# A change to a kernel

A Trainium2 kernel in raw Bass. Each change is traced through the code before it is run; then its result is given, and at the end why.

## The inputs

From the reference program:

~~~python
kernel_name = 'mk_seq_postln_d1_jaxref_r4_a7640d'
_drawn_inputs = setup_inputs
def setup_inputs(seed: int=0):
    np.random.seed(seed)
    _w = jnp.asarray
    def _L0_attn_setup():
        import jax, jax.numpy as jnp
        import numpy as np
        B, S, D, H = (2, 512, 512, 16)
        HD = D // H
        key = jax.random.key(seed)
        kx, kq, kk, kv, ko = jax.random.split(key, 5)
        scale = 1.0 / np.sqrt(D)
        return {'x': jax.random.normal(kx, (B, S, D), dtype=jnp.float32), 'wq': jax.random.normal(kq, (D, D), dtype=jnp.float32) * scale, 'wk': jax.random.normal(kk, (D, D), dtype=jnp.float32) * scale, 'wv': jax.random.normal(kv, (D, D), dtype=jnp.float32) * scale, 'wo': jax.random.normal(ko, (D, D), dtype=jnp.float32) * scale}
    _L0_attn_in = _L0_attn_setup()
    def _L0_ffn_setup():
        import jax, jax.numpy as jnp
        import numpy as np
        RANK = 64
        SCALING = 1.0 / RANK
        TEMPERATURE = 1.0
        key = jax.random.key(seed)
        k_x, k_a, k_b, k_w = jax.random.split(key, 4)
        B_, S, D = (4, 512, 512)
        E, R, O = (8, RANK, 512)
        x = jax.random.normal(k_x, (B_, S, D), dtype=jnp.float32)
        A = jax.random.normal(k_a, (E, R, D), dtype=jnp.float32) * (1.0 / np.sqrt(D))
        Bw = jax.random.normal(k_b, (E, O, R), dtype=jnp.float32) * 0.02
        Wr = jax.random.normal(k_w, (E, D), dtype=jnp.float32) * (1.0 / np.sqrt(D))
        br = jnp.zeros((E,), dtype=jnp.float32)
        return {'x': x, 'A': A, 'B': Bw, 'Wr': Wr, 'br': br}
    _L0_ffn_in = _L0_ffn_setup()
    _d = {'L0_attn_x': _L0_attn_in['x'], 'L0_attn_wq': _L0_attn_in['wq'], 'L0_attn_wk': _L0_attn_in['wk'], 'L0_attn_wv': _L0_attn_in['wv'], 'L0_attn_wo': _L0_attn_in['wo'], 'L0_ffn_A': _L0_ffn_in['A'], 'L0_ffn_B': _L0_ffn_in['B'], 'L0_ffn_Wr': _L0_ffn_in['Wr'], 'L0_ffn_br': _L0_ffn_in['br']}
    _x0 = _d['L0_attn_x']
    _d['L0_attn_x'] = jax.random.normal(jax.random.fold_in(jax.random.key(seed), 1), (4, 1024, 512), dtype=_x0.dtype)
    del _x0
    return _d
def setup_inputs(seed=0):
    import zlib
    import numpy as np
    out = dict(_drawn_inputs(seed))
    spreads = {'L0_ffn_br': (0.0, 0.8)}
    factors = {'L0_ffn_A': 8.0, 'L0_ffn_B': 8.0, 'L0_ffn_Wr': 8.0}
    for name, (base, spread) in spreads.items():
        noise = np.random.default_rng([zlib.crc32(name.encode()), seed]).standard_normal(out[name].shape)
        drawn = base * np.exp(spread * noise) if base else spread * noise
        out[name] = jnp.asarray(drawn.astype(out[name].dtype))
    for name, factor in factors.items():
        out[name] = (out[name] * factor).astype(out[name].dtype)
    return out
~~~

## The kernel

This version passes the check below. Parts that the changes do not touch are left out, as marked.

~~~python
from contextlib import ExitStack
import concourse.bass as bass
from concourse import mybir
class Batch:
    def __init__(self, loop, offset=0):
        self.loop, self.offset = loop, offset
        self.first = type(loop) is int and loop + offset == 0
    def __add__(self, n):
        return Batch(self.loop, self.offset + n)
    def __sub__(self, n):
        return Batch(self.loop, self.offset - n)
    def count(self, a_batch, n):
        return self.loop * a_batch + (self.offset * a_batch + n)
def build_attention_lora_moe_block(nc, xT, x, wqT, wkT, wvT, woT, aT, bT, wrT, br, out):
    f32, f32r = mybir.dt.float32, mybir.dt.float32r
    ALU, ACT, AX = mybir.AluOpType, mybir.ActivationFunctionType, mybir.AxisListType
    D, TOK = xT.shape
    B, S, _ = x.shape
    E = br.shape[1]
    R = aT.shape[1] // E
    HD = 32
    H = D // HD
    KT = D // 128
    QC = S // 512
    KB = S // 128
    PAIRS = H // 2
    QUADS = H // 4
    UNITS = 2 * KB
    SCORES = UNITS * QC
    MAXES = 2 * KB * QC
    ADDS = UNITS - 2
    KS = 3 * HD + 2
    NP, NSC, NMX = 6, 2, 3
    HALF = KB // 2
    START = 1
    EPS, SCALING = 1e-5, 1.0 / R
    STACK_INCS = 6 * 16
    K_HI, K_LO, Q_HI, Q_LO = range(4)
    first, final = Batch(0), Batch(B - 1)
    ctx = ExitStack()
    with ctx:
        def sb(name, shape, dt=f32):
            return ctx.enter_context(nc.sbuf_tensor(name, shape, dt))
        def ps(name, shape):
            return ctx.enter_context(nc.psum_tensor(name, shape, f32))
        def sem(name):
            return ctx.enter_context(nc.semaphore(name))
        wq_s, wk_s, wv_s, wo_s = (sb(n, [128, KT, D]) for n in ("wq_s", "wk_s", "wv_s", "wo_s"))
# ... lines 49 to 53 left out
        V = sb("V", [128, KB, D])
        P = sb("P", [128, NP, S])
        Psum = sb("Psum", [128, 2, S])
        attT = sb("attT", [128, KT, S])
# ... lines 58 to 74 left out
        pv, den, w = ps("pv", [128, 512]), ps("den", [128, 512]), ps("w", [128, 512])
        const_ready, ident_zero, x_loaded = sem("const_ready"), sem("ident_zero"), sem("x_loaded")
        w_loaded = {n: sem(f"{n}_loaded") for n in ("wq", "wk", "wv", "tail_w")}
        qk_ready, hi_done, lo_done = sem("qk_ready"), sem("hi_done"), sem("lo_done")
        v_ready, v_done = sem("v_ready"), sem("v_done")
        stack_free, stack_loaded = sem("stack_free"), [sem(f"stack_loaded{i}") for i in range(2)]
        m_loaded = sem("m_loaded")
        mx_ready, mx_done, comb_done = sem("mx_ready"), sem("mx_done"), sem("comb_done")
        mt_ready, mrow_done = sem("mt_ready"), sem("mrow_done")
        sc_ready, exp_done, pv_done, pv_copied = sem("sc_ready"), sem("exp_done"), sem("pv_done"), sem("pv_copied")
        add_done, den_done, den_copied = sem("add_done"), sem("den_done"), sem("den_copied")
        rden_done, norm_done = sem("rden_done"), sem("norm_done")
        r_loaded, o_ready, o_read = sem("r_loaded"), sem("o_ready"), sem("o_read")
        stats_done, mv_done, ve_done, rstd_done = sem("stats_done"), sem("mv_done"), sem("ve_done"), sem("rstd_done")
        y_done, t1_ready, yT_done, h_ready = sem("y_done"), sem("t1_ready"), sem("yT_done"), sem("h_ready")
        nlmax_done, lexp_done, gate_step, hm_done = sem("nlmax_done"), sem("lexp_done"), sem("gate_step"), sem("hm_done")
        t2_ready, hmT_done, z_ready, z_read = sem("t2_ready"), sem("hmT_done"), sem("z_ready"), sem("z_read")
        out_done, out_stored = sem("out_done"), [sem(f"out_stored{i}") for i in range(2)]
        MAX_FIRST, MAX_LAST, MAX_T = 3, 13, 14
        DEN_AT, REC_AT = 3, (14, 15)
        SPLIT = 6
        LAST_Z = 9
        QK_SLOTS = {0: 1, 2: 2, 4: 3, 6: 0}
        def tail_pieces():
            pieces = []
            for t in range(KB):
                pieces += [("t1", t), ("h", t)] + ([("z", t - 1)] if t else []) + [("t2", t)]
            return pieces + [("z", KB - 1)]
        def plan(tail, v_there):
            at = {(p, MAX_T): ("max_t", None) for p in range(PAIRS)}
            for p in QK_SLOTS:
                for n in range(4):
                    at[p, {0: 4 + n, 6: 7 + 2 * n}.get(p, 4 + 3 * n)] = ("qk", n)
            for kb, k in enumerate((4, 6, 8, 11, 13, 15)):
                at[7, k] = ("v", kb)
            if not v_there:
                at[0, 0], at[0, 2] = ("v", 6), ("v", 7)
            if tail:
                for t in range(KB):
                    at[1, 1 + 2 * t] = ("o", t)
                pieces = tail_pieces()
                weight = {"t1": 1, "h": 5, "z": 4, "t2": 1}
                total = sum(weight[kind] for kind, _ in pieces)
                spots = [(p, k) for p in range(2, SPLIT) for k in range(UNITS)
                         if (p, k) <= (SPLIT - 1, LAST_Z) and (p, k) not in at]
                placed, spent = 0, 0
                for n, spot in enumerate(spots):
                    if placed < len(pieces) and spent * (len(spots) - 1) <= total * n:
                        at[spot] = pieces[placed]
                        spent += weight[pieces[placed][0]]
                        placed += 1
                assert placed == len(pieces)
            return at
        def position(spot):
            return UNITS * spot[0] + spot[1]
        PLAN = {flags: plan(*flags) for flags in ((True, False), (False, True))}
        LN_STATS, LN_APPLY = {}, {}
        for spot, (kind, t) in PLAN[True, False].items():
            if kind in ("o", "z") and t % HALF == HALF - 1:
# ... lines 134 to 137 left out
        def after(b, p):
            return (b, p + 1) if p + 1 < PAIRS else (b + 1, 0)
        def before(b, p):
            return (b, p - 1) if p else (b - 1, PAIRS - 1)
        def max_items(at, p, k):
            time = [5 if at.get((p, step), ("", 0))[0] in ("qk", "v", "o", "h", "z") else 2
                    for step in range(MAX_FIRST, MAX_LAST + 1)]
            if not MAX_FIRST <= k <= MAX_LAST:
                return range(0)
            until = [round(MAXES * sum(time[:n]) / sum(time)) for n in (k - MAX_FIRST, k - MAX_FIRST + 1)]
            return range(*until)
        def stacks_there(b, q):
            return stack_loaded[q % 2], b.count(PAIRS // 2 * STACK_INCS, (q // 2 + 1) * STACK_INCS)
        def adds_until(unit):
            p, k = divmod(unit, UNITS)
            return ADDS * p + (k + 1 if k < 2 else k - 1)
        CONSTS = 3 + 3 + E
        GATE_STEPS = 4 + 1
        LAST_BANK = {"t1": mx[0], "h": mx[2], "t2": mx[1], "z": sc[1]}
        def o_bank(t):
            return (w, sc[0])[t % 2]
        def rotate(count, buffers, shifted):
# ... lines 160 to 163 left out
        BUFFER, BUFFER_BEFORE = rotate(PAIRS * UNITS, NP, [2, 3])
        BANK, BANK_BEFORE = rotate(PAIRS * SCORES, NSC, [])
        MAX_BANK, MAX_BANK_BEFORE = rotate(PAIRS * MAXES, NMX, [1])
        def fresh(engine, loop):
            copy = engine.alloc_register()
            engine.reg_mov(copy, loop)
            return engine.snap(copy, donate=True)
        def start(engine, *semaphores):
            for s in semaphores:
                engine.sem_inc(s, START)
# ... lines 174 to 191 left out
            def rows(tensor, b, t, n):
                return tensor.rearrange("b s d -> (b s) d")[bass.ds(b.count(S, 128 * t), 128 * n), :] \
                    .rearrange("(t p) d -> p t d", p=128)
# ... lines 195 to 198 left out
            def slot(b, p, tail, more):
                if more or p + 1 < PAIRS:
                    load_stacks(*after(b, p))
                if p == SPLIT and more:
                    sp.wait_ge(qk_ready, b.count(4 * QUADS, 4 * QUADS + START))
                    sp.dma_start(xT_s[:, :, :], xT_v[:, :, bass.ds(b.count(S, S), S)]).then_inc(x_loaded, 16)
                if p == 7:
                    for stored in out_stored:
                        sp.wait_ge(stored, b.count(16, 16))
                    sp.dma_start(r[:, :, :], rows(x, b, 0, KB)).then_inc(r_loaded, 16)
                if more or p + 1 < PAIRS:
                    load_max(*after(b, p))
                if p == SPLIT - 1 and tail:
                    store(b - 1, 0)
                    store(b - 1, 1)
# ... lines 214 to 233 left out
        def _(pool):
            start(pool, add_done, ve_done, rstd_done)
            pool.dma_start(wk_s[:, :, :], wkT.rearrange("(k p) n -> p k n", p=128)).then_inc(w_loaded["wk"], 16)
            pool.dma_start(wv_s[:, :, :], wvT.rearrange("(k p) n -> p k n", p=128)).then_inc(w_loaded["wv"], 16)
            for s, d in ((wo_s, woT), (a_s, aT), (b_s, bT), (wr_s, wrT)):
                pool.dma_start(s[:, :, :], d.rearrange("(k p) n -> p k n", p=128)).then_inc(w_loaded["tail_w"], 16)
            pool.dma_start(br_s[:, :], br).then_inc(w_loaded["tail_w"], 16)
            pool.memset(ident[:, :], 0.0).then_inc(ident_zero, 1)
            pool.wait_ge(ident_zero, 1)
            pool.affine_select(out=ident[:, :], in_=ident[:, :], compare_op=ALU.not_equal, fill=1.0,
                               base=0, pattern=[[-1, 128]], channel_multiplier=1).then_inc(const_ready, 1)
            pool.memset(mhalf[:, :], -0.5).then_inc(const_ready, 1)
            pool.memset(eps_s[:, :], EPS).then_inc(const_ready, 1)
            pool.wait_ge(const_ready, CONSTS)
            def add(b, p, k):
                unit = UNITS * p + k
                pool.wait_ge(exp_done, b.count(PAIRS * SCORES, QC * (unit + 1) + START))
                if k < 4:
                    pool.wait_ge(den_done, b.count(PAIRS, p + START))
                    so_far = P[:, BUFFER[unit - 2], :]
                else:
                    pool.wait_ge(add_done, b.count(PAIRS * ADDS, ADDS * p + k - 3 + START))
                    so_far = Psum[:, k % 2, :]
                pool.tensor_tensor(Psum[:, k % 2, :], so_far, P[:, BUFFER[unit], :], ALU.add).then_inc(add_done, 1)
            def reciprocal_deviation(b, n, half):
                at = b.count(4, 2 * n + half + 1 + START)
                tiles = slice(HALF * half, HALF * half + HALF)
                pool.wait_ge(mv_done, at)
                pool.tensor_tensor(ve[:, :], mv[:, tiles, 1], eps_s[:, :], ALU.add).then_inc(ve_done, 1)
                pool.wait_ge(ve_done, at)
                pool.tensor_tensor(rstd[:, tiles], ve[:, :], mhalf[:, :], ALU.pow).then_inc(rstd_done, 1)
            def slot(b, p, tail):
                for k in range(UNITS):
                    if k >= 2:
                        add(b, p, k)
                    if tail and (p, k) in LN_STATS:
                        reciprocal_deviation(b - 1, *LN_STATS[p, k])
# ... lines 271 to 284 left out
        def _(pe):
            reader = {}
            def take(bank, semaphore, value):
                if bank.name in reader:
                    pe.wait_ge(*reader[bank.name])
                reader[bank.name] = (semaphore, value + START)
            def qk(b, g, n, bank, between=None):
                ws, c = (wq_s, wk_s)[n // 2], n % 2
                if n == 0:
                    pe.wait_ge(x_loaded, b.count(16, 16))
                take(bank, lo_done, b.count(4 * QUADS, 4 * g + n + 1))
                for kt in range(KT):
                    done = pe.matmul(bank[:, :], ws[:, kt, 128 * g:128 * g + 128], xT_s[:, kt, 512 * c:512 * c + 512],
                                     start=(kt == 0), stop=(kt == KT - 1))
                    if between and kt < KT - 1:
                        between()
                done.then_inc(qk_ready, 1)
            def v(b, kb, bank, between=None):
                take(bank, v_done, b.count(KB, kb + 1))
                for kt in range(KT):
                    done = pe.matmul(bank[:, :], xT_s[:, kt, 128 * kb:128 * kb + 128], wv_s[:, kt, :],
                                     start=(kt == 0), stop=(kt == KT - 1))
                    if between and kt < KT - 1:
                        between()
                done.then_inc(v_ready, 1)
            def max_item(b, q, m):
                i, qb, c = m // (KB * QC), m // QC % KB, m % QC
                at = MAXES * q + m
                if m == 0:
                    pe.wait_ge(*stacks_there(b, q))
                if not (b.first and at < NMX):
                    pe.wait_ge(mx_done, b.count(PAIRS * MAXES, MAX_BANK_BEFORE[at] + 1 + START))
                pe.matmul(mx[MAX_BANK[at]][:, :], stacks[0:3 * HD, q % 2, 1, i, 128 * qb:128 * qb + 128],
                          stacks[0:3 * HD, q % 2, 0, i, 512 * c:512 * c + 512], start=True, stop=True).then_inc(mx_ready, 1)
            def max_t(b, q, bank):
                pe.wait_ge(comb_done, b.count(3 * PAIRS, 3 * q + 3 + START))
                take(bank, mrow_done, b.count(PAIRS, q + 1))
                pe.transpose(bank[0:32, 0:128], nm[:, :, :].rearrange("p a c -> p (a c)").bitcast(f32),
                             ident[:, :]).then_inc(mt_ready, 1)
            def score(b, p, k, c):
                kb, i = k // 2, k % 2
                u = SCORES * p + QC * k + c
                if k == 0 and c == 0:
                    pe.wait_ge(*stacks_there(b, p))
                    pe.wait_ge(m_loaded, b.count(PAIRS * 32, 32 * p + 32))
                if not (b.first and u < NSC):
                    pe.wait_ge(exp_done, b.count(PAIRS * SCORES, BANK_BEFORE[u] + 1 + START))
                pe.matmul(sc[BANK[u]][:, :], stacks[0:KS, p % 2, 0, i, 128 * kb:128 * kb + 128],
                          stacks[0:KS, p % 2, 1, i, 512 * c:512 * c + 512], start=True, stop=True).then_inc(sc_ready, 1)
            def out_block(b, p, kb):
                pe.wait_ge(exp_done, b.count(PAIRS * SCORES, QC * (UNITS * p + 2 * kb + 2) + START))
                if p == 0:
                    pe.wait_ge(v_done, b.count(KB, kb + 1 + START))
                if kb == 0 and not (b.first and p == 0):
                    pe.wait_ge(pv_copied, b.count(PAIRS, p + START))
                for c in range(QC):
                    for i in range(2):
                        at = HD * (2 * c + i)
                        h = 2 * p + i
                        done = pe.matmul(pv[at:at + HD, :], V[:, kb, HD * h:HD * h + HD],
                                         P[:, BUFFER[UNITS * p + 2 * kb + i], 512 * c:512 * c + 512],
                                         start=(kb == 0), stop=(kb == KB - 1))
                done.then_inc(pv_done, 1)
            def denominators(b, p):
                pe.wait_ge(add_done, b.count(PAIRS * ADDS, ADDS * (p + 1) + START))
                if not (b.first and p == 0):
                    pe.wait_ge(den_copied, b.count(PAIRS, p + START))
                take(den, den_copied, b.count(PAIRS, p + 1))
                for c in range(QC):
                    for i in range(2):
                        at = HD * (2 * c + i)
                        done = pe.matmul(den[at:at + HD, :], ones[:, :], Psum[:, i, 512 * c:512 * c + 512],
                                         start=True, stop=True)
                done.then_inc(den_done, 1)
            def o(b, t, bank, between=None):
                if t == 0:
                    pe.wait_ge(norm_done, b.count(2 * PAIRS, 2 * PAIRS + START))
                take(bank, o_read, b.count(KB, t + 1))
                for kt in range(KT):
                    done = pe.matmul(bank[:, :], attT[:, kt, 128 * t:128 * t + 128], wo_s[:, kt, :],
                                     start=(kt == 0), stop=(kt == KT - 1))
                    if between and kt < KT - 1:
                        between()
                done.then_inc(o_ready, 1)
            def t1(b, t, bank, between=None):
                take(bank, yT_done, b.count(KB, t + 1))
                pe.wait_ge(y_done, b.count(KB, t + 1 + START))
                for kt in range(KT):
                    done = pe.transpose(bank[:, 128 * kt:128 * kt + 128], r[:, t, 128 * kt:128 * kt + 128], ident[:, :])
                done.then_inc(t1_ready, 1)
            def h(b, t, bank, between=None):
                pe.wait_ge(yT_done, b.count(KB, t + 1 + START))
                take(den, hm_done, b.count(KB, t + 1))
# ... lines 378 to 381 left out
                for kt in range(KT):
                    done = pe.matmul(bank[:, :], yT[:, 128 * kt:128 * kt + 128], a_s[:, kt, :],
                                     start=(kt == 0), stop=(kt == KT - 1))
                    if between and kt < KT - 1:
                        between()
                done.then_inc(h_ready, 1)
            def t2(b, t, bank, between=None):
                take(bank, hmT_done, b.count(KB, t + 1))
                pe.wait_ge(hm_done, b.count(KB, t + 1 + START))
                for kt in range(KT):
                    done = pe.transpose(bank[:, 128 * kt:128 * kt + 128], hm[:, 128 * kt:128 * kt + 128], ident[:, :])
                done.then_inc(t2_ready, 1)
            def z(b, t, bank, between=None):
                pe.wait_ge(hmT_done, b.count(KB, t + 1 + START))
                take(bank, z_read, b.count(KB, t + 1))
                for kt in range(KT):
                    done = pe.matmul(bank[:, :], hmT[:, 128 * kt:128 * kt + 128], b_s[:, kt, :],
                                     start=(kt == 0), stop=(kt == KT - 1))
                    if between and kt < KT - 1:
                        between()
                done.then_inc(z_ready, 1)
            def slot(b, p, tail, v_there, more):
                at = PLAN[tail, v_there]
                for k in range(UNITS):
                    maxima = iter(max_items(at, p, k) if more or p + 1 < PAIRS else ())
                    def between():
                        for m in maxima:
                            max_item(*after(b, p), m)
                            return
                    score(b, p, k, 0)
                    between()
                    score(b, p, k, 1)
                    between()
                    if k == 1 and not (v_there and p == 0):
                        out_block(*before(b, p), KB - 1)
                    if k % 2 == 1 and k >= 3:
                        out_block(b, p, (k - 3) // 2)
                    if k == DEN_AT and not (v_there and p == 0):
                        denominators(*before(b, p))
                    kind, n = at.get((p, k), (None, None))
                    if kind == "max_t" and (more or p + 1 < PAIRS):
                        max_t(*after(b, p), w)
                    elif kind == "qk" and (more or p < 6):
                        qk(b + (p == 6), QK_SLOTS[p], n, w, between)
                    elif kind == "v" and (more or p == 0):
                        v(b + (p == 7), n, w, between)
                    elif kind in ("o", "t1", "h", "t2", "z"):
                        {"o": o, "t1": t1, "h": h, "t2": t2, "z": z}[kind](b - 1, n, w, between)
                    for m in maxima:
                        max_item(*after(b, p), m)
            start(pe, qk_ready, v_ready, mx_ready, mt_ready, sc_ready, pv_done, den_done, o_ready, t1_ready, h_ready,
                  t2_ready, z_ready)
            pe.wait_ge(const_ready, CONSTS)
            pe.wait_ge(w_loaded["wq"], 16)
            pe.wait_ge(w_loaded["wk"], 16)
            for n in range(4):
                qk(first, 0, n, (w, pv)[n % 2])
            pe.wait_ge(w_loaded["wv"], 16)
            for kb in range(KB):
                v(first, kb, (w, pv)[kb % 2])
                for m in range(4 * kb, 4 * kb + 4):
                    max_item(first, 0, m)
            max_t(first, 0, w)
            pe.wait_ge(v_done, KB + START)
            for p in range(SPLIT):
                slot(first, p, False, True, True)
            pe.wait_ge(w_loaded["tail_w"], 16 * 5)
# ... lines 449 to 461 left out
            denominators(final, PAIRS - 1)
            pe.wait_ge(exp_done, B * PAIRS * SCORES + START)
            pe.wait_ge(mx_done, B * PAIRS * MAXES + START)
            for t in range(KB):
                o(final, t, o_bank(t))
            for kind, t in tail_pieces():
                {"t1": t1, "h": h, "t2": t2, "z": z}[kind](final, t, LAST_BANK[kind])
        @block.scalar
        def _(act):
            start(act, hi_done, v_done, mrow_done, exp_done, pv_copied, den_copied, yT_done, lexp_done, hmT_done, stack_free)
            act.dma_start(wq_s[:, :, :], wqT.rearrange("(k p) n -> p k n", p=128)).then_inc(w_loaded["wq"], 16)
            def hi_part(b, g, n, bank):
                act.wait_ge(qk_ready, b.count(4 * QUADS, 4 * g + n + 1 + START))
                if n == 0 and not (b.first and g == 0):
                    for back in (1, 2):
                        act.wait_ge(*(stacks_there(b, 2 * g - back) if g else stacks_there(b - 1, PAIRS - back)))
                act.activation(parts[:, (Q_HI, K_HI)[n // 2], 512 * (n % 2):512 * (n % 2) + 512], bank[:, :],
                               ACT.Copy).then_inc(hi_done, 1)
            def copy_v(b, kb, bank):
                act.wait_ge(v_ready, b.count(KB, kb + 1 + START))
                if not (b.first):
                    act.wait_ge(pv_done, b.count(PAIRS * KB, -KB + kb + 1 + START))
                act.activation(V[:, kb, :], bank[:, :], ACT.Copy).then_inc(v_done, 1)
            def copy_max(b, q, bank):
                act.wait_ge(mt_ready, b.count(PAIRS, q + 1 + START))
                if not (b.first and q == 0):
                    act.wait_ge(m_loaded, b.count(PAIRS * 32, 32 * q))
                act.activation(mrow[:, :], bank[0:32, 0:128], ACT.Copy).then_inc(mrow_done, 1)
            def copy_out(b, p):
                act.wait_ge(pv_done, b.count(PAIRS * KB, KB * p + KB + START))
                act.wait_ge(norm_done, b.count(PAIRS * 2, 2 * p + START))
                act.activation(pv_s[:, :], pv[:, :], ACT.Copy).then_inc(pv_copied, 1)
            def copy_denominators(b, p):
                act.wait_ge(den_done, b.count(PAIRS, p + 1 + START))
                act.wait_ge(norm_done, b.count(PAIRS * 2, 2 * p + START))
                act.activation(rden[:, :], den[:, :], ACT.Copy).then_inc(den_copied, 1)
            def free_stacks(b, q):
                act.wait_ge(lo_done, b.count(4 * QUADS, 4 * (q // 2) + 4 + START))
                act.sem_inc(stack_free, 1)
            def exp(b, p, k):
                unit = UNITS * p + k
                if not (b.first and unit < NP):
                    last, last_b = BUFFER_BEFORE[unit], b
                    if last < 0:
                        last, last_b = last + PAIRS * UNITS, b - 1
                    act.wait_ge(pv_done, last_b.count(PAIRS * KB, last // 2 + 1 + START))
                    act.wait_ge(add_done, last_b.count(PAIRS * ADDS, adds_until(last) + START))
                for c in range(QC):
                    u = QC * unit + c
                    act.wait_ge(sc_ready, b.count(PAIRS * SCORES, u + 1 + START))
                    act.activation(P[:, BUFFER[unit], 512 * c:512 * c + 512], sc[BANK[u]][:, :],
                                   ACT.Exp).then_inc(exp_done, 1)
            def softmax_sum(b, t):
                act.wait_ge(nlmax_done, b.count(KB, t + 1 + START))
                act.activation(lexp[:, :], den[:, 0:E], ACT.Exp, bias=nlmax[:, :],
                               accum_out=lsum[:, :]).then_inc(lexp_done, 1)
            def copy_yT(b, t, bank):
                act.wait_ge(t1_ready, b.count(KB, t + 1 + START))
                act.wait_ge(h_ready, b.count(KB, t + START))
                act.activation(yT[:, :], bank[:, :], ACT.Copy).then_inc(yT_done, 1)
            def copy_hmT(b, t, bank):
                act.wait_ge(t2_ready, b.count(KB, t + 1 + START))
                act.wait_ge(z_ready, b.count(KB, t + START))
                act.activation(hmT[:, :], bank[:, :], ACT.Copy).then_inc(hmT_done, 1)
            def slot(b, p, tail, v_there, more):
                at = PLAN[tail, v_there]
                if more or p + 1 < PAIRS:
                    free_stacks(*after(b, p))
                for k in range(UNITS):
                    exp(b, p, k)
                    if k == 1 and not (v_there and p == 0):
                        copy_out(*before(b, p))
                    if k == DEN_AT and not (v_there and p == 0):
                        copy_denominators(*before(b, p))
                    kind, n = at.get((p, k), (None, None))
                    if kind == "max_t" and (more or p + 1 < PAIRS):
                        copy_max(*after(b, p), w)
                    elif kind == "qk" and (more or p < 6):
                        hi_part(b + (p == 6), QK_SLOTS[p], n, w)
                    elif kind == "v" and (more or p == 0):
                        copy_v(b + (p == 7), n, w)
                    elif kind == "t1":
                        copy_yT(b - 1, n, w)
                    elif kind == "h":
                        softmax_sum(b - 1, n)
                    elif kind == "t2":
                        copy_hmT(b - 1, n, w)
            for n in range(4):
                hi_part(first, 0, n, (w, pv)[n % 2])
            free_stacks(first, 0)
            for kb in range(KB):
                copy_v(first, kb, (w, pv)[kb % 2])
            copy_max(first, 0, w)
            for p in range(SPLIT):
# ... lines 556 to 574 left out
        def _(dve):
            def lo_part(b, g, n, bank):
                hi, lo = ((Q_HI, Q_LO), (K_HI, K_LO))[n // 2]
                cols = slice(512 * (n % 2), 512 * (n % 2) + 512)
                dve.wait_ge(hi_done, b.count(4 * QUADS, 4 * g + n + 1 + START))
                dve.tensor_tensor(parts[:, lo, cols], bank[:, :], parts[:, hi, cols].bitcast(f32),
                                  ALU.subtract).then_inc(lo_done, 1)
            def max_item(b, q, m):
                at = MAXES * q + m
                dve.wait_ge(mx_ready, b.count(PAIRS * MAXES, at + 1 + START))
                dve.tensor_reduce(mxc[:, q % 2, m:m + 1], mx[MAX_BANK[at]][:, :], AX.X, ALU.max).then_inc(mx_done, 1)
                if m == MAXES - 1:
                    n = b.count(3 * PAIRS, 3 * q + START)
                    dve.wait_ge(mx_done, b.count(PAIRS * MAXES, at + 1 + START))
                    dve.tensor_reduce(mm[:, :], mxc[:, q % 2, :].rearrange("p (a c) -> p a c", c=QC), AX.X,
                                      ALU.max).then_inc(comb_done, 1)
                    if not (b.first and q == 0):
                        dve.wait_ge(mt_ready, b.count(PAIRS, q + START))
                    dve.wait_ge(comb_done, n + 1)
                    dve.tensor_scalar(nm[:, 0, :], mm[:, :], -1.0, None, ALU.mult).then_inc(comb_done, 1)
                    dve.wait_ge(comb_done, n + 2)
                    dve.scalar_tensor_tensor(out=nm[:, 1, :], in0=mm[:, :], scalar=-1.0, in1=nm[:, 0, :].bitcast(f32),
                                             op0=ALU.mult, op1=ALU.subtract).then_inc(comb_done, 1)
            def reciprocal_piece(b, p, n):
                dve.wait_ge(den_copied, b.count(PAIRS, p + 1 + START))
                dve.reciprocal(rden[:, 128 * n:128 * n + 128], rden[:, 128 * n:128 * n + 128]).then_inc(rden_done, 1)
            def normalise(b, p):
                dve.wait_ge(rden_done, b.count(PAIRS * 4, 4 * p + 4 + START))
                dve.wait_ge(pv_copied, b.count(PAIRS, p + 1 + START))
                if p == 0:
                    dve.wait_ge(o_ready, b.count(KB, START))
                for c in range(QC):
                    dve.tensor_tensor(attT[64 * (p % 2):64 * (p % 2) + 64, p // 2, 512 * c:512 * c + 512],
                                      pv_s[64 * c:64 * c + 64, :], rden[64 * c:64 * c + 64, :],
                                      ALU.mult).then_inc(norm_done, 1)
            def statistics(b, n, t):
                at = b.count(2 * KB, n * KB + t + 1 + START)
                dve.bn_stats(stats[:, t, :], r[:, t, :]).then_inc(stats_done, 1)
                if t % HALF == HALF - 1:
                    dve.wait_ge(stats_done, at)
                    dve.memset(settle[:, :], 0.0)
                    for tile in range(t - HALF + 1, t + 1):
                        done = dve.bn_aggr(mv[:, tile, :], stats[:, tile, :])
                    done.then_inc(mv_done, 1)
            def residual_attention(b, t, bank):
                if t == 0:
                    dve.wait_ge(r_loaded, b.count(16, 16))
                dve.wait_ge(o_ready, b.count(KB, t + 1 + START))
                dve.tensor_tensor(r[:, t, :], bank[:, :], r[:, t, :], ALU.add).then_inc(o_read, 1)
                dve.wait_ge(o_read, b.count(KB, t + 1 + START))
                statistics(b, 0, t)
            def residual_experts(b, t, bank):
                dve.wait_ge(z_ready, b.count(KB, t + 1 + START))
                dve.tensor_tensor(r[:, t, :], bank[:, :], r[:, t, :], ALU.add).then_inc(z_read, 1)
                dve.wait_ge(z_read, b.count(KB, t + 1 + START))
                statistics(b, 1, t)
            def layer_norm(b, n, t):
                dve.wait_ge(rstd_done, b.count(4, 2 * n + t // HALF + 1 + START))
                dve.tensor_scalar(r[:, t, :], r[:, t, :], mv[:, t, 0:1], rstd[:, t:t + 1], ALU.subtract,
                                  ALU.mult).then_inc((y_done, out_done)[n], 1)
            def gates(b, t, bank):
                at = b.count(KB * GATE_STEPS, t * GATE_STEPS + START)
                dve.wait_ge(h_ready, b.count(KB, t + 1 + START))
                dve.tensor_reduce(lmax[:, :], den[:, 0:E], AX.X, ALU.max).then_inc(gate_step, 1)
                dve.wait_ge(gate_step, at + 1)
                dve.tensor_scalar(nlmax[:, :], lmax[:, :], -1.0, None, ALU.mult).then_inc(nlmax_done, 1)
                dve.wait_ge(lexp_done, b.count(KB, t + 1 + START))
                dve.reciprocal(lrec[:, :], lsum[:, :]).then_inc(gate_step, 1)
# ... lines 643 to 652 left out
                                         in0=bank[:, :].rearrange("p (e r) -> p e r", e=E), scalar=SCALING,
                                         in1=gate[:, :].unsqueeze(2).to_broadcast([128, E, R]),
                                         op0=ALU.mult, op1=ALU.mult).then_inc(hm_done, 1)
            def slot(b, p, tail, v_there, more):
                at = PLAN[tail, v_there]
                last = before(b, p)
                for k in range(UNITS):
                    if more or p + 1 < PAIRS:
                        for m in max_items(at, p, k):
                            max_item(*after(b, p), m)
                    if k == 0 and not (v_there and p < 2):
                        normalise(*before(*last))
                    if k in REC_AT and not (v_there and p == 0):
                        for n in range(2):
                            reciprocal_piece(*last, 2 * REC_AT.index(k) + n)
                    kind, n = at.get((p, k), (None, None))
                    if kind == "qk" and (more or p < 6):
                        lo_part(b + (p == 6), QK_SLOTS[p], n, w)
                    elif kind == "o":
                        residual_attention(b - 1, n, w)
                    elif kind == "h":
                        gates(b - 1, n, w)
                    elif kind == "z":
                        residual_experts(b - 1, n, w)
                    if tail and (p, k) in LN_APPLY:
                        layer_norm(b - 1, *LN_APPLY[p, k])
            start(dve, lo_done, mx_done, comb_done, rden_done, norm_done, o_read, stats_done, mv_done, y_done,
                  nlmax_done, gate_step, hm_done, z_read, out_done)
            dve.memset(stacks[3 * HD:KS, :, 0, :, :].bitcast(f32), 1.0).then_inc(const_ready, 1)
            dve.memset(ones[:, :], 1.0).then_inc(const_ready, 1)
# ... lines 683 to 717 left out
def kernel(L0_attn_x, L0_attn_wq, L0_attn_wk, L0_attn_wv, L0_attn_wo, L0_ffn_A, L0_ffn_B, L0_ffn_Wr, L0_ffn_br):
# ... lines 719 to 737 left out
    args = [nc.dram_tensor(n, a.shape, mybir.dt.from_np(a.dtype), kind="ExternalInput").ap() for n, a in arrays.items()]
    out = nc.dram_tensor("out", x.shape, mybir.dt.float32, kind="ExternalOutput").ap()
# ... lines 740 to 743 left out
~~~

## The check

Each version is built for the chip and then run in the instruction-level simulator with its race detector on. The run must end, and the outputs must be finite and agree with the reference within bounds. A version can fail by a data race, a semaphore race, a deadlock, NaN or inf, wrong values, a read of memory that it has not written, or a refusal by the build. The simulator fills memory that was never written with NaN and refuses most reads of bytes that still belong to an earlier tile.

## Change 1, to the kernel above

~~~diff
--- before.py
+++ after.py
@@ -28,7 +28,7 @@
     UNITS = 2 * KB
     SCORES = UNITS * QC
     MAXES = 2 * KB * QC
-    ADDS = UNITS - 2
+    ADDS = UNITS - 4
     KS = 3 * HD + 2
     NP, NSC, NMX = 6, 2, 3
     HALF = KB // 2
@@ -82,36 +82,42 @@
         mx_ready, mx_done, comb_done = sem("mx_ready"), sem("mx_done"), sem("comb_done")
         mt_ready, mrow_done = sem("mt_ready"), sem("mrow_done")
         sc_ready, exp_done, pv_done, pv_copied = sem("sc_ready"), sem("exp_done"), sem("pv_done"), sem("pv_copied")
-        add_done, den_done, den_copied = sem("add_done"), sem("den_done"), sem("den_copied")
+        first_added, add_done, den_done, den_copied = sem("first_added"), sem("add_done"), sem("den_done"), sem("den_copied")
         rden_done, norm_done = sem("rden_done"), sem("norm_done")
+        part_ready, part_read = sem("part_ready"), sem("part_read")
         r_loaded, o_ready, o_read = sem("r_loaded"), sem("o_ready"), sem("o_read")
         stats_done, mv_done, ve_done, rstd_done = sem("stats_done"), sem("mv_done"), sem("ve_done"), sem("rstd_done")
         y_done, t1_ready, yT_done, h_ready = sem("y_done"), sem("t1_ready"), sem("yT_done"), sem("h_ready")
         nlmax_done, lexp_done, gate_step, hm_done = sem("nlmax_done"), sem("lexp_done"), sem("gate_step"), sem("hm_done")
         t2_ready, hmT_done, z_ready, z_read = sem("t2_ready"), sem("hmT_done"), sem("z_ready"), sem("z_read")
         out_done, out_stored = sem("out_done"), [sem(f"out_stored{i}") for i in range(2)]
-        MAX_FIRST, MAX_LAST, MAX_T = 3, 13, 14
+        MAX_FIRST, MAX_LAST, MAX_T = 3, 12, 13
+        ADD_AT = (4, 5)
         DEN_AT, REC_AT = 3, (14, 15)
         SPLIT = 6
         LAST_Z = 9
+        V_EARLY = 6
         QK_SLOTS = {0: 1, 2: 2, 4: 3, 6: 0}
         def tail_pieces():
-            pieces = []
+            pieces = [("t1", 0)]
             for t in range(KB):
-                pieces += [("t1", t), ("h", t)] + ([("z", t - 1)] if t else []) + [("t2", t)]
+                pieces += [("h", t)] + [("t1", t + 1)] * (t + 1 < KB) + [("z", t - 1)] * (t > 0) + [("t2", t)]
             return pieces + [("z", KB - 1)]
-        def plan(tail, v_there):
+        def plan(tail, last):
             at = {(p, MAX_T): ("max_t", None) for p in range(PAIRS)}
-            for p in QK_SLOTS:
-                for n in range(4):
-                    at[p, {0: 4 + n, 6: 7 + 2 * n}.get(p, 4 + 3 * n)] = ("qk", n)
-            for kb, k in enumerate((4, 6, 8, 11, 13, 15)):
+            if last:
+                for t, k in enumerate((6, 7, 8, 9, 10, 11, 12, 14)):
+                    at[7, k] = ("o_part", t)
+                return at
+            for p, steps in ((0, (4, 5, 6, 7)), (2, (4, 7, 10, 12)), (4, (4, 7, 10, 12)), (6, (7, 9, 11, 14))):
+                for n, k in enumerate(steps):
+                    at[p, k] = ("qk", n)
+            for kb, k in enumerate((4, 6, 8, 10, 12, 15)):
                 at[7, k] = ("v", kb)
-            if not v_there:
-                at[0, 0], at[0, 2] = ("v", 6), ("v", 7)
+            at[0, 0], at[0, 2] = ("v", V_EARLY), ("v", V_EARLY + 1)
             if tail:
-                for t in range(KB):
-                    at[1, 1 + 2 * t] = ("o", t)
+                for t, k in enumerate((1, 3, 5, 7, 9, 11, 14, 15)):
+                    at[1, k] = ("o", t)
                 pieces = tail_pieces()
                 weight = {"t1": 1, "h": 5, "z": 4, "t2": 1}
                 total = sum(weight[kind] for kind, _ in pieces)
@@ -127,7 +133,7 @@
             return at
         def position(spot):
             return UNITS * spot[0] + spot[1]
-        PLAN = {flags: plan(*flags) for flags in ((True, False), (False, True))}
+        PLAN = {flags: plan(*flags) for flags in ((False, False), (True, False), (True, True))}
         LN_STATS, LN_APPLY = {}, {}
         for spot, (kind, t) in PLAN[True, False].items():
             if kind in ("o", "z") and t % HALF == HALF - 1:
@@ -150,7 +156,7 @@
             return stack_loaded[q % 2], b.count(PAIRS // 2 * STACK_INCS, (q // 2 + 1) * STACK_INCS)
         def adds_until(unit):
             p, k = divmod(unit, UNITS)
-            return ADDS * p + (k + 1 if k < 2 else k - 1)
+            return ADDS * p + k - 3
         CONSTS = 3 + 3 + E
         GATE_STEPS = 4 + 1
         LAST_BANK = {"t1": mx[0], "h": mx[2], "t2": mx[1], "z": sc[1]}
@@ -248,13 +254,12 @@
             def add(b, p, k):
                 unit = UNITS * p + k
                 pool.wait_ge(exp_done, b.count(PAIRS * SCORES, QC * (unit + 1) + START))
-                if k < 4:
-                    pool.wait_ge(den_done, b.count(PAIRS, p + START))
-                    so_far = P[:, BUFFER[unit - 2], :]
+                if k < 6:
+                    pool.wait_ge(first_added, b.count(PAIRS * 2, 2 * p + k - 3 + START))
                 else:
-                    pool.wait_ge(add_done, b.count(PAIRS * ADDS, ADDS * p + k - 3 + START))
-                    so_far = Psum[:, k % 2, :]
-                pool.tensor_tensor(Psum[:, k % 2, :], so_far, P[:, BUFFER[unit], :], ALU.add).then_inc(add_done, 1)
+                    pool.wait_ge(add_done, b.count(PAIRS * ADDS, ADDS * p + k - 5 + START))
+                pool.tensor_tensor(Psum[:, k % 2, :], Psum[:, k % 2, :], P[:, BUFFER[unit], :],
+                                   ALU.add).then_inc(add_done, 1)
             def reciprocal_deviation(b, n, half):
                 at = b.count(4, 2 * n + half + 1 + START)
                 tiles = slice(HALF * half, HALF * half + HALF)
@@ -264,7 +269,7 @@
                 pool.tensor_tensor(rstd[:, tiles], ve[:, :], mhalf[:, :], ALU.pow).then_inc(rstd_done, 1)
             def slot(b, p, tail):
                 for k in range(UNITS):
-                    if k >= 2:
+                    if k >= 4:
                         add(b, p, k)
                     if tail and (p, k) in LN_STATS:
                         reciprocal_deviation(b - 1, *LN_STATS[p, k])
@@ -356,13 +361,22 @@
                         done = pe.matmul(den[at:at + HD, :], ones[:, :], Psum[:, i, 512 * c:512 * c + 512],
                                          start=True, stop=True)
                 done.then_inc(den_done, 1)
-            def o(b, t, bank, between=None):
+            def o_part(t, bank, between):
+                if t == 0:
+                    pe.wait_ge(norm_done, final.count(2 * PAIRS, 2 * PAIRS - 4 + START))
+                take(bank, part_read, t + 1)
+                for kt in range(KT - 1):
+                    done = pe.matmul(bank[:, :], attT[:, kt, 128 * t:128 * t + 128], wo_s[:, kt, :],
+                                     start=(kt == 0), stop=(kt == KT - 2))
+                    between()
+                done.then_inc(part_ready, 1)
+            def o(b, t, bank, between=None, chunks=range(KT)):
                 if t == 0:
                     pe.wait_ge(norm_done, b.count(2 * PAIRS, 2 * PAIRS + START))
                 take(bank, o_read, b.count(KB, t + 1))
-                for kt in range(KT):
+                for kt in chunks:
                     done = pe.matmul(bank[:, :], attT[:, kt, 128 * t:128 * t + 128], wo_s[:, kt, :],
-                                     start=(kt == 0), stop=(kt == KT - 1))
+                                     start=(kt == chunks[0]), stop=(kt == KT - 1))
                     if between and kt < KT - 1:
                         between()
                 done.then_inc(o_ready, 1)
@@ -400,8 +414,8 @@
                     if between and kt < KT - 1:
                         between()
                 done.then_inc(z_ready, 1)
-            def slot(b, p, tail, v_there, more):
-                at = PLAN[tail, v_there]
+            def slot(b, p, tail, opening, more):
+                at = PLAN[tail, not more]
                 for k in range(UNITS):
                     maxima = iter(max_items(at, p, k) if more or p + 1 < PAIRS else ())
                     def between():
@@ -412,11 +426,11 @@
                     between()
                     score(b, p, k, 1)
                     between()
-                    if k == 1 and not (v_there and p == 0):
+                    if k == 1 and not (opening and p == 0):
                         out_block(*before(b, p), KB - 1)
                     if k % 2 == 1 and k >= 3:
                         out_block(b, p, (k - 3) // 2)
-                    if k == DEN_AT and not (v_there and p == 0):
+                    if k == DEN_AT and not (opening and p == 0):
                         denominators(*before(b, p))
                     kind, n = at.get((p, k), (None, None))
                     if kind == "max_t" and (more or p + 1 < PAIRS):
@@ -425,11 +439,13 @@
                         qk(b + (p == 6), QK_SLOTS[p], n, w, between)
                     elif kind == "v" and (more or p == 0):
                         v(b + (p == 7), n, w, between)
+                    elif kind == "o_part":
+                        o_part(n, w, between)
                     elif kind in ("o", "t1", "h", "t2", "z"):
                         {"o": o, "t1": t1, "h": h, "t2": t2, "z": z}[kind](b - 1, n, w, between)
                     for m in maxima:
                         max_item(*after(b, p), m)
-            start(pe, qk_ready, v_ready, mx_ready, mt_ready, sc_ready, pv_done, den_done, o_ready, t1_ready, h_ready,
+            start(pe, part_ready, qk_ready, v_ready, mx_ready, mt_ready, sc_ready, pv_done, den_done, o_ready, t1_ready, h_ready,
                   t2_ready, z_ready)
             pe.wait_ge(const_ready, CONSTS)
             pe.wait_ge(w_loaded["wq"], 16)
@@ -437,12 +453,17 @@
             for n in range(4):
                 qk(first, 0, n, (w, pv)[n % 2])
             pe.wait_ge(w_loaded["wv"], 16)
-            for kb in range(KB):
-                v(first, kb, (w, pv)[kb % 2])
-                for m in range(4 * kb, 4 * kb + 4):
+            maxima = iter(range(MAXES))
+            def few_maxima():
+                for _, m in zip(range(NMX), maxima):
                     max_item(first, 0, m)
+            for kb in range(V_EARLY):
+                v(first, kb, (w, pv)[kb % 2], few_maxima if kb >= 2 else None)
+                if kb >= 2:
+                    few_maxima()
+            assert not list(maxima)
             max_t(first, 0, w)
-            pe.wait_ge(v_done, KB + START)
+            pe.wait_ge(v_done, V_EARLY + START)
             for p in range(SPLIT):
                 slot(first, p, False, True, True)
             pe.wait_ge(w_loaded["tail_w"], 16 * 5)
@@ -463,7 +484,7 @@
             pe.wait_ge(exp_done, B * PAIRS * SCORES + START)
             pe.wait_ge(mx_done, B * PAIRS * MAXES + START)
             for t in range(KB):
-                o(final, t, o_bank(t))
+                o(final, t, o_bank(t), chunks=range(KT - 1, KT))
             for kind, t in tail_pieces():
                 {"t1": t1, "h": h, "t2": t2, "z": z}[kind](final, t, LAST_BANK[kind])
         @block.scalar
@@ -505,7 +526,10 @@
                     if last < 0:
                         last, last_b = last + PAIRS * UNITS, b - 1
                     act.wait_ge(pv_done, last_b.count(PAIRS * KB, last // 2 + 1 + START))
-                    act.wait_ge(add_done, last_b.count(PAIRS * ADDS, adds_until(last) + START))
+                    if last % UNITS < 4:
+                        act.wait_ge(first_added, last_b.count(PAIRS * 2, last // UNITS * 2 + last % 2 + 1 + START))
+                    else:
+                        act.wait_ge(add_done, last_b.count(PAIRS * ADDS, adds_until(last) + START))
                 for c in range(QC):
                     u = QC * unit + c
                     act.wait_ge(sc_ready, b.count(PAIRS * SCORES, u + 1 + START))
@@ -523,15 +547,15 @@
                 act.wait_ge(t2_ready, b.count(KB, t + 1 + START))
                 act.wait_ge(z_ready, b.count(KB, t + START))
                 act.activation(hmT[:, :], bank[:, :], ACT.Copy).then_inc(hmT_done, 1)
-            def slot(b, p, tail, v_there, more):
-                at = PLAN[tail, v_there]
+            def slot(b, p, tail, opening, more):
+                at = PLAN[tail, not more]
                 if more or p + 1 < PAIRS:
                     free_stacks(*after(b, p))
                 for k in range(UNITS):
                     exp(b, p, k)
-                    if k == 1 and not (v_there and p == 0):
+                    if k == 1 and not (opening and p == 0):
                         copy_out(*before(b, p))
-                    if k == DEN_AT and not (v_there and p == 0):
+                    if k == DEN_AT and not (opening and p == 0):
                         copy_denominators(*before(b, p))
                     kind, n = at.get((p, k), (None, None))
                     if kind == "max_t" and (more or p + 1 < PAIRS):
@@ -549,7 +573,7 @@
             for n in range(4):
                 hi_part(first, 0, n, (w, pv)[n % 2])
             free_stacks(first, 0)
-            for kb in range(KB):
+            for kb in range(V_EARLY):
                 copy_v(first, kb, (w, pv)[kb % 2])
             copy_max(first, 0, w)
             for p in range(SPLIT):
@@ -595,6 +619,12 @@
                     dve.wait_ge(comb_done, n + 2)
                     dve.scalar_tensor_tensor(out=nm[:, 1, :], in0=mm[:, :], scalar=-1.0, in1=nm[:, 0, :].bitcast(f32),
                                              op0=ALU.mult, op1=ALU.subtract).then_inc(comb_done, 1)
+            def first_add(b, p, i):
+                unit = UNITS * p + 2 + i
+                dve.wait_ge(exp_done, b.count(PAIRS * SCORES, QC * (unit + 1) + START))
+                dve.wait_ge(den_done, b.count(PAIRS, p + START))
+                dve.tensor_tensor(Psum[:, i, :], P[:, BUFFER[unit - 2], :], P[:, BUFFER[unit], :],
+                                  ALU.add).then_inc(first_added, 1)
             def reciprocal_piece(b, p, n):
                 dve.wait_ge(den_copied, b.count(PAIRS, p + 1 + START))
                 dve.reciprocal(rden[:, 128 * n:128 * n + 128], rden[:, 128 * n:128 * n + 128]).then_inc(rden_done, 1)
@@ -616,6 +646,11 @@
                     for tile in range(t - HALF + 1, t + 1):
                         done = dve.bn_aggr(mv[:, tile, :], stats[:, tile, :])
                     done.then_inc(mv_done, 1)
+            def residual_part(t, bank):
+                if t == 0:
+                    dve.wait_ge(r_loaded, final.count(16, 16))
+                dve.wait_ge(part_ready, t + 1 + START)
+                dve.tensor_tensor(r[:, t, :], bank[:, :], r[:, t, :], ALU.add).then_inc(part_read, 1)
             def residual_attention(b, t, bank):
                 if t == 0:
                     dve.wait_ge(r_loaded, b.count(16, 16))
@@ -653,21 +688,25 @@
                                          in0=bank[:, :].rearrange("p (e r) -> p e r", e=E), scalar=SCALING,
                                          in1=gate[:, :].unsqueeze(2).to_broadcast([128, E, R]),
                                          op0=ALU.mult, op1=ALU.mult).then_inc(hm_done, 1)
-            def slot(b, p, tail, v_there, more):
-                at = PLAN[tail, v_there]
+            def slot(b, p, tail, opening, more):
+                at = PLAN[tail, not more]
                 last = before(b, p)
                 for k in range(UNITS):
                     if more or p + 1 < PAIRS:
                         for m in max_items(at, p, k):
                             max_item(*after(b, p), m)
-                    if k == 0 and not (v_there and p < 2):
+                    if k in ADD_AT:
+                        first_add(b, p, ADD_AT.index(k))
+                    if k == 0 and not (opening and p < 2):
                         normalise(*before(*last))
-                    if k in REC_AT and not (v_there and p == 0):
+                    if k in REC_AT and not (opening and p == 0):
                         for n in range(2):
                             reciprocal_piece(*last, 2 * REC_AT.index(k) + n)
                     kind, n = at.get((p, k), (None, None))
                     if kind == "qk" and (more or p < 6):
                         lo_part(b + (p == 6), QK_SLOTS[p], n, w)
+                    elif kind == "o_part":
+                        residual_part(n, w)
                     elif kind == "o":
                         residual_attention(b - 1, n, w)
                     elif kind == "h":
@@ -676,7 +715,7 @@
                         residual_experts(b - 1, n, w)
                     if tail and (p, k) in LN_APPLY:
                         layer_norm(b - 1, *LN_APPLY[p, k])
-            start(dve, lo_done, mx_done, comb_done, rden_done, norm_done, o_read, stats_done, mv_done, y_done,
+            start(dve, part_read, first_added, lo_done, mx_done, comb_done, rden_done, norm_done, o_read, stats_done, mv_done, y_done,
                   nlmax_done, gate_step, hm_done, z_read, out_done)
             dve.memset(stacks[3 * HD:KS, :, 0, :, :].bitcast(f32), 1.0).then_inc(const_ready, 1)
             dve.memset(ones[:, :], 1.0).then_inc(const_ready, 1)
~~~

### Trace

1. The diff, in order.
- `ADDS` goes from 14 to 12, and three semaphores are new: `first_added`, `part_ready`, `part_read`.
- The maxima end at step 12, `MAX_T` is 13, and `tail_pieces` moves `t1(t+1)` before `z`/`t2`.
- `plan` is keyed (tail, last), with `o_part` in slot 7 of the last batch; o, qk and v steps shift.
- `adds_until`, Pool `add` and the Pool `slot` start at k=4. DVE gains `first_add`, which writes `Psum`.
- PE gains `o_part`, `o` gains `chunks`, and the opening does six v blocks with maxima between their matmuls.
- ACT `exp` waits on `first_added` for old units with k<4. DVE gains `residual_part`, which updates `r`.

2. Constants: KT=4, QC=2, KB=8, PAIRS=8, UNITS=16, SCORES=32, MAXES=32. Pool adds k=4..15 are 12 per pair, matching `ADDS`. `add(p,4)` waits `first_added` 2p+1 and `add(p,5)` waits 2p+2, each above START. `add(p,6)` waits `add_done` 12p+1, which is add k=4 of the same half. `add(p,15)` waits 12p+10, which is add k=13. `denominators` waits 12(p+1). The chain is exact.

3. Who writes `Psum` first? `first_add(b,p,i)` waits `exp_done` for unit 16p+2+i, which also covers unit-2, since one in-order ACT queue increments it. It also waits `den_done` p+START, meaning that `denominators` of the previous pair has read `Psum`. That matmul had waited for all of Pool's adds. At b=0, p=0 the value is START, and PE supplies it through `start`. Pool's dropped `den_done` wait is carried through `first_added`. Both inputs and the output are SBUF at partition 0, so the quadrant hazard that the Trainium skill's VectorE page describes does not arise.

4. Is a P buffer overwritten too soon? For old k=0 and k=2 the value is 2p+1 (half 0); for k=1 and k=3 it is 2p+2. `first_add` half 0 reads units 0 and 2, half 1 reads 1 and 3. For k=4, `adds_until` gives 12p+1, and for k=15, 12p+12. The `pv_done` wait remains. `rotate` is partly left out, but the formula is indexed by the old unit whatever its distance.

5. Can ACT and DVE lock? With distance 6, `exp(6)` needs DVE step 4. DVE step 4 needs maxima from PE step 4, whose scores need exp up to step 3, and `denominators` at PE step 3, which needs Pool's k=15 of the previous pair. `exp(7)` needs DVE step 5, then PE step 5, then `exp(4)`. Every edge goes backwards. Pool's `reciprocal_deviation` follows its add in a step, and DVE's `first_add` precedes `layer_norm` in its step, so that pair does not turn into a cycle.

6. Plan collisions at step 13: qk uses 4,7,10,12 and 7,9,11,14, and 4,5,6,7 in slot 0; v uses 4,6,8,10,12,15, and 0,2 in slot 0; o uses 1,3,5,7,9,11,14,15. None uses 13. V reuse in slot 7: out_block kb 0..5 runs at k=3,5,7,9,11,13, while v runs at 4,6,8,10,12,15, each later. PE and DVE call `max_items` with the same table, so the counts match. Maxima finish at step 12, before `max_t` at 13.

7. Does the early return for `last` drop qk, v 6/7 or the tail of the final batch? The printed opening calls slots 0 to 5 with more=True. `p == SPLIT and more`, together with `qk` for the next batch at p=6, shows that `more` discriminates slots 6 and 7. The calls for later batches are in left-out lines; the old key pairs were (True, False) and (False, True), and (True, True) now suits a final slot with tail true. Nothing printed contradicts this.

8. Opening. Six v blocks; `few_maxima` issues up to 3, four times per block from kb=2: 12, 24, then 32 in kb=4. `zip(range(NMX), maxima)` pulls the range first, so no item is lost, and the assertion holds. `max_item` 0 waits for the stacks; ACT's `free_stacks` precedes every `copy_v`, so it cannot be held up. Blocks 6 and 7 come at (0,0) and (0,2) from `PLAN[False, False]`. Bank w waits `mrow_done` at (0,0) and `v_done` at (0,2). `out_block` waits `v_done` kb+1. `pv` is free after `v_done` 6+START, since kb=5 was its last use.

9. Tail order. The tail now runs t1(0), h(0), t1(1), t2(0), h(1), t1(2), z(0), t2(1). `copy_yT(1)` waits `h_ready` 1, and h(0) is already issued. `copy_hmT(1)` waits `z_ready` 1, and z(0) comes before t2(1). `hm` is overwritten only after h(t), which PE completes after t2(t-1); the Trainium skill's TensorE page states that matmuls complete in program order.
Placement: slots 2..5 give 11+15+11+10=47 spots against weight 88. z(7) needs spent 84, so n=44, spot (5,7). All 32 pieces fit. z(3) falls at n=25, spot (3,15), as the old order also gives. t1(1) lands at (2,5), well after o(3) at (1,7); t1(4) lands at (3,8), well after o(7) at (1,15). The LN rules are left out.

10. `o_part`: chunks kt=0..2 of `attT` hold pairs 0..5. Its wait is 16-4=12 of `norm_done` in the final batch, exactly those pairs. DVE normalises pair 5 at slot 7, step 0, and the first part is at step 6. Pairs 6 and 7 write chunk 3, which `o_part` never reads. The group starts at kt=0 and stops at kt=2. The later `o` uses `chunks=range(3,4)`, so start and stop are both true at kt=3. The sum is complete.

11. Is `r` safe? `residual_part(0)` waits `r_loaded` final.count(16,16), fed by SP in slot 7. `take(w, part_read, t+1)` adds START; DVE waits `part_ready` t+1+START. Both starts are present, and only the final batch uses them. Then `residual_attention` reads `r` written on the same engine: is there completion order? In the printed path no other w user follows `o_part(7)`, so `o(final,0,w)` waits `part_read` 8+START, and DVE then waits `o_ready`. That closes the read-after-write for every tile. The odd tiles use sc[0], issued after that wait and after the `exp_done` wait.

12. The final loops for ACT and DVE are left out. With a plain per-tile order in ACT, PE's `t1(1)` needs only yT 1 read and `t2(0)` needs `hm_done` 1, so neither order forms a cycle. No SBUF or PSUM tensor is added.

13. Forecast: the riskiest new access is the final `residual_attention` read of `r` after `residual_part`, closed by `take` on w with `part_read` 8. Next is the P reuse, closed by the `first_added` wait in `exp`. No printed line leads to a failure, so a pass is expected; the residual doubt is in the left-out slot calls and LN spots.

Verdict before the run: it passes the check (chance of passing: 87 in 100).

### Result

The version passed the check.

## Why change 1 passed

A near version deadlocked:

~~~text
DeadlockException: Deadlock detected!
simulate(): machine quiescent with 56 timeline(s) still parked — deadlock:
  core 0 I-1491: parked on SemWait { wait: SyncWait { sync_type: semaphore, id: 117, ant_name: Some("mx_done"), wait_mode: sem_ge_imm, wait_value: Some(11), wait_reg: None }, receive_overhead_ns: 29 }
  core 0 I-345: parked on SemWait { wait: SyncWait { sync_type: semaphore, id: 122, ant_name: Some("exp_done"), wait_mode: sem_ge_imm, wait_value: Some(11), wait_reg: None }, receive_overhe
~~~

From that version to this one:

~~~diff
--- before.py
+++ after.py
@@ -456,5 +456,5 @@
             maxima = iter(range(MAXES))
             def few_maxima():
-                for m, _ in zip(maxima, range(NMX)):
+                for _, m in zip(range(NMX), maxima):
                     max_item(first, 0, m)
             for kb in range(V_EARLY):
~~~

The easiest place to break was the opening, where `few_maxima` draws from one shared iterator. `for _, m in zip(range(NMX), maxima)` asks the range first, so when the range ends nothing is taken from `maxima`. PE then issues all 32 maxima, in the order in which DVE reduces them.

The near version wrote `zip(maxima, range(NMX))`. After three pairs, `zip` takes a fourth item and then finds the range empty, so each of the first eight calls drops one: 3, 7, 11 and so on. `assert not list(maxima)` still holds, because the items are consumed.

The message fits. PE issues 0, 1, 2, 4, 5, 6, 8, 9, 10, which are nine matmuls. DVE reduces nine, leaving `mx_done` at 10 with START=1. The next item is 12. With a bank distance of three (likely; the body of `rotate` is left out), its wait is 9+1+START=11, the parked value. Items 4, 8, 9 and 10 ask for 3, 7, 8 and 9 and get them. The `exp_done` 11 wait is likely Pool's `add` for unit 4 (2*5+1), stuck downstream.

The rule, that `zip` pulls its arguments left to right, is Python's. The waits come from the code, and the deadlock from the message.

The trace in hindsight. Step 8 decided it: it checked the `zip` order and counted 12, 24, 32.

Step 9 has two false placements. "z(7) needs spent 84, so n=44, spot (5,7)": t2(7), with spent 83, already takes n=44, so z(7) lands at n=45, spot (5,8). "z(3) falls at n=25, spot (3,15)": t1(5), with spent 46, takes n=25, so z(3) lands at n=26, spot (4,0); only the old order gives (3,15). All 32 pieces still fit. Step 12's "PE's `t1(1)` needs only yT 1 read" is too narrow: `t1` also waits `y_done` t+1+START, so it needs DVE's layer norm of tile 1 as well.

Steps 4, 7, 9 and 12 leaned on left-out lines: `rotate`, the later slot calls, the LN spots and the final loops. The pass settles these for the simulator, including whether `PLAN[True, True]` drops tail work; the chip is not run.

To carry over. When a change feeds a shared iterator through `zip` in limited batches, check that the limiting range is the first argument, and count the issued items against the consumer's loop; an assertion that the iterator is empty does not show that every item was issued.
